# A change to a kernel

A Trainium2 kernel in Tile for eight cores. Each change is traced through the code before it is run; then its result is given, and at the end why.

## The inputs

From the reference program:

~~~python
kernel_name = 'mk_seq_preln_d1_jaxref_r8_94be7d'
_drawn_inputs = setup_float32
def setup_float32(seed: int=0):
    np.random.seed(seed)
    _w = jnp.asarray
    def _L0_attn_setup():
        import jax, jax.numpy as jnp
        import numpy as np
        D_MODEL = 128
        NUM_HEADS = 16
        DEPTH = D_MODEL // NUM_HEADS
        def _split_heads(t, B, S):
            return t.reshape(B, S, NUM_HEADS, DEPTH).transpose(0, 2, 1, 3)
        key = jax.random.key(0)
        ks = jax.random.split(key, 5)
        B, S = (2, 256)
        scale = 1.0 / np.sqrt(D_MODEL)
        return {'x': jax.random.normal(ks[0], (B, S, D_MODEL), dtype=jnp.float32), 'wq': jax.random.normal(ks[1], (D_MODEL, D_MODEL), dtype=jnp.float32) * scale, 'wk': jax.random.normal(ks[2], (D_MODEL, D_MODEL), dtype=jnp.float32) * scale, 'wv': jax.random.normal(ks[3], (D_MODEL, D_MODEL), dtype=jnp.float32) * scale, 'wo': jax.random.normal(ks[4], (D_MODEL, D_MODEL), dtype=jnp.float32) * scale, 'bo': jnp.zeros((D_MODEL,), dtype=jnp.float32)}
    _L0_attn_in = _L0_attn_setup()
    def _L0_ffn_setup():
        import jax, jax.numpy as jnp
        import numpy as np
        TOP_K = 2
        def _mlp(x, w_fc, w_proj):
            return jnp.square(jax.nn.relu(x @ w_fc.T)) @ w_proj.T
        key = jax.random.key(0)
        ks = jax.random.split(key, 6)
        B, S, D, E = (4, 256, 128, 8)
        d_ff = 4 * D
        x = jax.random.normal(ks[0], (B, S, D), dtype=jnp.float32)
        router_w = jax.random.normal(ks[1], (E, D), dtype=jnp.float32) * 0.02
        w_fc = jax.random.normal(ks[2], (E, d_ff, D), dtype=jnp.float32) * 0.02
        w_proj = jax.random.normal(ks[3], (E, D, d_ff), dtype=jnp.float32) * 0.02
        shared_fc = jax.random.normal(ks[4], (d_ff, D), dtype=jnp.float32) * 0.02
        shared_proj = jax.random.normal(ks[5], (D, d_ff), dtype=jnp.float32) * 0.02
        return {'x': x, 'router_w': router_w, 'w_fc': w_fc, 'w_proj': w_proj, 'shared_fc': shared_fc, 'shared_proj': shared_proj}
    _L0_ffn_in = _L0_ffn_setup()
    _d = {'L0_attn_x': _L0_attn_in['x'], 'L0_attn_wq': _L0_attn_in['wq'], 'L0_attn_wk': _L0_attn_in['wk'], 'L0_attn_wv': _L0_attn_in['wv'], 'L0_attn_wo': _L0_attn_in['wo'], 'L0_attn_bo': _L0_attn_in['bo'], 'L0_ffn_router_w': _L0_ffn_in['router_w'], 'L0_ffn_w_fc': _L0_ffn_in['w_fc'], 'L0_ffn_w_proj': _L0_ffn_in['w_proj'], 'L0_ffn_shared_fc': _L0_ffn_in['shared_fc'], 'L0_ffn_shared_proj': _L0_ffn_in['shared_proj']}
    _x0 = _d['L0_attn_x']
    _d['L0_attn_x'] = jax.random.normal(jax.random.fold_in(jax.random.key(0), 1), (32, 256, 128), dtype=_x0.dtype)
    del _x0
    return _d
def setup_float32(seed=0):
    import zlib
    import numpy as np
    out = dict(_drawn_inputs(seed))
    spreads = {'L0_attn_bo': (0.0, 0.1)}
    factors = {'L0_ffn_router_w': 3.234, 'L0_ffn_w_fc': 3.116, 'L0_ffn_w_proj': 2.854}
    for name, (base, spread) in spreads.items():
        noise = np.random.default_rng([zlib.crc32(name.encode()), seed]).standard_normal(out[name].shape)
        drawn = base * np.exp(spread * noise) if base else spread * noise
        out[name] = jnp.asarray(drawn.astype(out[name].dtype))
    for name, factor in factors.items():
        out[name] = (out[name] * factor).astype(out[name].dtype)
    return out
def setup_inputs():
    return {k: jnp.asarray(v).astype(jnp.bfloat16) for k, v in setup_float32(0).items()}
~~~

## The kernel

This version passes the check below.

~~~python
from concourse import bass, mybir
from concourse.libnrt import PhysicalAddress, get_dma_mask_from_physical, logical_to_physical_core_id
from concourse.masks import make_identity
BF = mybir.dt.bfloat16
F32 = mybir.dt.float32
ACTF = mybir.ActivationFunctionType
ALU = mybir.AluOpType
AX = mybir.AxisListType
NB = 4
D = 128
E = 8
SCALE = 1.0 / (8.0 ** 0.5)
MAX_SCHATTEN = (80.0 * 8.0 ** 0.5 / 128.0) ** 8
def input_shard_spec():
    cores = ("core_a", "core_b", "hbm")
    return {
        "L0_attn_x": (cores, None, None),
        "L0_ffn_w_fc": (cores, None, None),
        "L0_ffn_w_proj": (cores, None, None),
    }
def _rank0_sends(tc, cc, dst, src, sem):
    for arm in tc.SwitchCoreId([mybir.EngineType.Pool], n=128):
        me = arm.logical % 8
        base = arm.logical - me
        root = _phys(base)
        if me:
            cc.remote_dma(dst[:, me], src, remote_sem=sem, pid=root.pnc, routing_id=root.rid,
                          dma_engine_mask=_mask(arm.logical, base))
        else:
            total = sum(bin(_mask(base + r, base)).count("1") for r in range(1, 8))
            cc.wait_entry_barrier(synchronizes=[dst[:]])
            cc.wait_inc(sem, total, acquire=[dst[:]])
def _phys(logical):
    return PhysicalAddress.from_phys(logical_to_physical_core_id(logical))
def _mask(src, dst):
    return get_dma_mask_from_physical(logical_to_physical_core_id(src), logical_to_physical_core_id(dst))
def kernel(tc, ins, outs):
    nc = tc.nc
    x, out = ins["L0_attn_x"], outs[0]
    with (
        tc.sbuf_pool(name="const", bufs=1) as cp,
        tc.sbuf_pool(name="work", bufs=2) as wp,
        tc.sbuf_pool(name="hid", bufs=4) as hp,
        tc.psum_pool(name="big", bufs=2) as pb,
        tc.psum_pool(name="acc", bufs=1) as pa,
        tc.tile_pool(name="dram", bufs=2, space=bass.MemoryType.DRAM) as dp,
    ):
        nc.scalar.preload_act_table_set("natural_log_exp_and_others")
        x_sb = cp.tile([128, NB, 2, D], BF, name="x_sb")
        wts = {}
        for n in ("wq", "wk", "wv", "wo"):
            wts[n] = cp.tile([D, D], BF, name=n)
        bo_b = cp.tile([128, D], BF, name="bo_b")
        rw = cp.tile([E, D], BF, name="rw")
        fc_nat = cp.tile([128, 2, 4, D], BF, name="fc_nat")
        pj_nat = cp.tile([128, 2, 512], BF, name="pj_nat")
        def ldw(eng, n):
            eng.dma_start(out=wts[n][:], in_=ins["L0_attn_" + n][:, :])
        nc.sync.dma_start(out=x_sb[:, 0], in_=x[0].rearrange("(p t) d -> p t d", t=2))
        ldw(nc.scalar, "wk")
        ldw(nc.sync, "wq")
        ldw(nc.scalar, "wv")
        ident = cp.tile([128, 128], BF, name="ident")
        make_identity(nc, ident[:])
        for b in range(1, NB):
            nc.sync.dma_start(out=x_sb[:, b], in_=x[b].rearrange("(p t) d -> p t d", t=2))
        nc.scalar.dma_start(out=fc_nat[:, 0], in_=ins["L0_ffn_w_fc"][0].rearrange("(p c) d -> p c d", c=4))
        nc.scalar.dma_start(out=pj_nat[:, 0], in_=ins["L0_ffn_w_proj"][0])
        nc.sync.dma_start(out=bo_b[:], in_=ins["L0_attn_bo"][None, :].to_broadcast([128, D]))
        ldw(nc.sync, "wo")
        nc.sync.dma_start(out=rw[:], in_=ins["L0_ffn_router_w"][:, :])
        nc.sync.dma_start(out=fc_nat[:, 1], in_=ins["L0_ffn_shared_fc"].rearrange("(p c) d -> p c d", c=4))
        nc.sync.dma_start(out=pj_nat[:, 1], in_=ins["L0_ffn_shared_proj"][:, :])
        eps = cp.tile([128, 1], F32, name="eps")
        nc.gpsimd.memset(eps[:], 1e-5)
        wqp = cp.tile([128, 2, 2, 128], BF, name="wqp")
        wkp = cp.tile([128, 2, 128], BF, name="wkp")
        nc.gpsimd.memset(wqp[:], 0.0)
        nc.gpsimd.memset(wkp[:], 0.0)
        wq4 = wts["wq"][:].rearrange("p (T g j d) -> p T g j d", T=2, g=4, j=2)
        wk4 = wts["wk"][:].rearrange("p (T gj d) -> p T gj d", T=2, d=8)
        wqp4 = wqp[:].rearrange("p T j (g jj d) -> p T j g jj d", g=4, jj=2)
        kbi = cp.tile([128, 1], F32, name="kbi")
        def consts():
            for j in range(2):
                nc.vector.tensor_copy(out=wqp4[:, :, j, :, j, 0:8], in_=wq4[:, :, :, j, :])
            nc.vector.tensor_copy(out=wkp[:].rearrange("p T (gj d) -> p T gj d", d=16)[:, :, :, 0:8], in_=wk4)
            nc.vector.reduce_sum(out=kbi[:], in_=ident[:].rearrange("p (a c) -> p a c", c=16)[:, :, 8], axis=AX.X)
        vm = cp.tile([128, NB, 2, 16, 9], BF, name="vm")
        nc.gpsimd.memset(vm[:, :, :, :, 8:9], 1.0)
        xb = cp.tile([128, NB, 2, D], F32, name="xb")
        rwT = cp.tile([D, E], BF, name="rwT")
        xnT = cp.tile([128, NB, 2, 128], BF, name="xnT")
        kT = cp.tile([128, 2, NB * 256], BF, name="kT")
        qT = cp.tile([128, 2, 2, NB * 256], BF, name="qT")
        wmine = cp.tile([128, 2, 1024], BF, name="wmine")
        wall = cp.tile([128, 8, 1024], BF, name="wall")
        def fcT(e, c):
            return (wmine[:, 1] if e == E else wall[:, e])[:, c * 128:(c + 1) * 128]
        def pjT(e, c):
            return (wmine[:, 1] if e == E else wall[:, e])[:, 512 + c * 128:512 + (c + 1) * 128]
        every = [cp.tile([128, 8, 2 * D], BF, name=f"every{b}") for b in range(NB)]
        def layernorm(src, dst, nt, tag):
            st = wp.tile([128, nt, 6], F32, tag=tag + "st", name="st")
            mv = wp.tile([128, nt, 2], F32, tag=tag + "mv", name="mv")
            for t in range(nt):
                nc.vector.bn_stats(out=st[:, t], in_=src[:, t])
                nc.vector.bn_aggr(out=mv[:, t], in_=st[:, t])
            rs = wp.tile([128, nt], F32, tag=tag + "rs", name="rs")
            nc.scalar.activation(out=rs[:], in_=mv[:, :, 1], func=ACTF.Ln, bias=eps[:])
            nc.scalar.activation(out=rs[:], in_=rs[:], func=ACTF.Exp, scale=-0.5)
            for t in range(nt):
                nc.vector.tensor_scalar(out=dst[:, t], in0=src[:, t], scalar1=mv[:, t, 0:1], scalar2=rs[:, t:t + 1],
                                        op0=ALU.subtract, op1=ALU.mult)
        xns = {}
        banks = ["m0", "m1", "m2", "yp"]
        def bank_tile(name):
            banks.append(banks.pop(0))
            return pa.tile([128, 512], F32, tag=banks[-1], name=name)
        def pro_ln(b):
            xns[b] = wp.tile([128, 2, D], BF, tag="xn", name="xn", bufs=4)
            layernorm(x_sb[:, b], xns[b], 2, "l1")
        def pro_t(b0, n):
            pp = bank_tile("pp")
            tpv = pp[:].bitcast(BF)
            for b in range(b0, b0 + n):
                for t in range(2):
                    c = 2 * (b - b0) + t
                    nc.tensor.transpose(tpv[:, c * 128:(c + 1) * 128], xns[b][:, t], ident[:])
            nc.vector.tensor_copy(out=xnT[:, b0:b0 + n].rearrange("p b t n -> p (b t n)"), in_=tpv[:, 0:256 * n])
        def pro_k(b):
            xT = xnT[:, b].rearrange("p t n -> p (t n)")
            kp = bank_tile("kp")[:].rearrange("p (T n) -> p T n", T=2)
            for T in range(2):
                nc.tensor.matmul(kp[:, T], lhsT=wkp[:, T], rhs=xT, start=True, stop=True)
            nc.vector.tensor_scalar(out=kT[:, :, 256 * b:256 * b + 256], in0=kp, scalar1=kbi[:], scalar2=None, op0=ALU.add)
        def pro_q(b, one_bank=False):
            xT = xnT[:, b].rearrange("p t n -> p (t n)")
            if not one_bank:
                qp = pb.tile([128, 2, 2, 256], F32, tag="big", name="qp")
            for T in range(2):
                qt = bank_tile("qp1")[:].rearrange("p (j n) -> p j n", j=2) if one_bank else qp[:, T]
                for j in range(2):
                    nc.tensor.matmul(qt[:, j], lhsT=wqp[:, T, j], rhs=xT, start=True, stop=True)
                act = nc.vector.tensor_copy if (T and b) else nc.scalar.copy
                act(out=qT[:, T, :, 256 * b:256 * b + 256], in_=qt)
        def pro_v(b):
            xT = xnT[:, b].rearrange("p t n -> p (t n)")
            vp = bank_tile("vp")
            for t in range(2):
                nc.tensor.matmul(vp[:, t * 128:(t + 1) * 128], lhsT=xT[:, t * 128:(t + 1) * 128], rhs=wts["wv"][:], start=True, stop=True)
            nc.vector.tensor_copy(out=vm[:, b, :, :, 0:8], in_=vp[:, 0:256].rearrange("p (t h d) -> p t h d", t=2, d=8))
        def weights(e):
            pv = pj_nat[:, e].rearrange("p (f c) -> p c f", c=4)
            for half in range(2):
                tpv = bank_tile("tpw")[:].bitcast(BF)
                for c in range(4):
                    nc.tensor.transpose(tpv[:, c * 128:(c + 1) * 128], pv[:, c] if half else fc_nat[:, e, c], ident[:])
                nc.vector.tensor_copy(out=wmine[:, e, half * 512:half * 512 + 512], in_=tpv[:, 0:512])
        def router_w():
            rpv = bank_tile("rps")[:].bitcast(BF)
            nc.tensor.transpose(rpv[:, 0:E], rw[:], ident[0:E, 0:E])
            nc.vector.tensor_copy(out=rwT[:], in_=rpv[:, 0:E])
        P_tiles = {}
        done = []
        def att_scores(b, i):
            T, kt = i // 2, i % 2
            done.append((att_scores, b, i))
            if b not in P_tiles:
                P_tiles[b] = wp.tile([128, 2, 16, 256], BF, tag="P", name="P", bufs=3)
            sps = [pb.tile([128, 2, 2, 256], F32, tag="big", name="sp") for _ in range(2)]
            for gp in range(2):
                for gg in range(2):
                    g = 2 * gp + gg
                    r = slice(32 * g, 32 * g + 32)
                    nc.tensor.matmul(sps[gp][:, gg], lhsT=kT[r, T, b * 256 + kt * 128:b * 256 + kt * 128 + 128],
                                     rhs=qT[r, T, :, b * 256:(b + 1) * 256], start=True, stop=True, tile_position=(32 * g, 0))
            for gp in range(2):
                h0 = 8 * T + 4 * gp
                nc.scalar.activation(out=P_tiles[b][:, kt, h0:h0 + 4].rearrange("p h q -> p (h q)"),
                                     in_=sps[gp][:].rearrange("p g j q -> p (g j q)"), func=ACTF.Exp, scale=SCALE)
        x1s, ctxs, cTs, x2s, xn2s, sqs, ffn_in, hss = {}, {}, {}, {}, {}, {}, {}, {}
        chain = {}
        def att_out(b):
            P = P_tiles[b]
            done.append((att_out, b))
            if b not in chain:
                chain[b] = pa.tile([128, 512], F32, tag=f"m{b % 3}", name="chain")
            nd = chain[b][:, 0:288].rearrange("p (t h d) -> p t h d", t=2, d=9)
            for h in range(16):
                for t in range(2):
                    for kt in range(2):
                        nc.tensor.matmul(nd[:, t, h], lhsT=P[:, kt, h, t * 128:(t + 1) * 128], rhs=vm[:, b, kt, h],
                                         start=(kt == 0), stop=(kt == 1))
            rec = wp.tile([128, 2, 16, 1], F32, tag="rec", name="rec")
            nc.vector.reciprocal(out=rec[:], in_=nd[:, :, :, 8:9])
            if b not in ctxs:
                ctxs[b] = wp.tile([128, 2, 16, 8], BF, tag="ctx", name="ctx")
            ctx = ctxs[b]
            nc.vector.tensor_mul(out=ctx[:], in0=nd[:, :, :, 0:8], in1=rec[:].to_broadcast([128, 2, 16, 8]))
        def att_t(b):
            ctx = ctxs[b]
            cpv = chain[b][:, 288:416].bitcast(BF)
            for t in range(2):
                nc.tensor.transpose(cpv[:, t * 128:(t + 1) * 128], ctx[:, t].rearrange("p h d -> p (h d)"), ident[:])
            cT = wp.tile([128, 256], BF, tag="cT", name="cT")
            nc.vector.tensor_copy(out=cT[:], in_=cpv[:, 0:256])
            cTs[b] = cT
        def att_wo(b):
            cT = cTs[b]
            op = chain[b][:, 0:256]
            for t in range(2):
                nc.tensor.matmul(op[:, t * 128:(t + 1) * 128], lhsT=cT[:, t * 128:(t + 1) * 128], rhs=wts["wo"][:], start=True, stop=True)
            x1 = wp.tile([128, 2, D], F32, tag="x1", name="x1", bufs=4)
            nc.vector.tensor_add(out=x1[:], in0=op[:, 0:256].rearrange("p (t d) -> p t d", t=2), in1=xb[:, b])
            x1s[b] = x1
        def ffn_ln(b):
            x1 = x1s[b]
            xn = wp.tile([128, 2, D], BF, tag="xn2", name="xn2")
            layernorm(x1, xn, 2, "l2")
            xn2s[b] = xn
        def ffn_t(b):
            xn = xn2s[b]
            tpv = chain[b][:, 288:416].bitcast(BF)
            for t in range(2):
                nc.tensor.transpose(tpv[:, t * 128:(t + 1) * 128], xn[:, t], ident[:])
            x2T = wp.tile([128, 2, 128], BF, tag="x2T", name="x2T", bufs=4)
            nc.vector.tensor_copy(out=x2T[:], in_=tpv[:, 0:256].rearrange("p (t n) -> p t n", t=2))
            x2s[b] = x2T
        def ffn_route(b):
            x2T = x2s[b]
            lg = chain[b][:, 416:432].rearrange("p (t e) -> p t e", t=2)
            for t in range(2):
                nc.tensor.matmul(lg[:, t], lhsT=x2T[:, t], rhs=rwT[:], start=True, stop=True)
            m8 = wp.tile([128, 2, E], F32, tag="m8", name="m8")
            for t in range(2):
                nc.vector.max(out=m8[:, t], in_=lg[:, t])
            dl = wp.tile([128, 2, E], F32, tag="dl", name="dl")
            nc.vector.tensor_sub(out=dl[:], in0=lg, in1=m8[:, :, 0:1].to_broadcast([128, 2, E]))
            mk = wp.tile([128, 2, E], F32, tag="mk", name="mk")
            nc.vector.tensor_tensor(out=mk[:], in0=lg, in1=m8[:, :, 1:2].to_broadcast([128, 2, E]), op=ALU.is_ge)
            ex = wp.tile([128, 2, 2, E], F32, tag="ex", name="ex")
            nc.scalar.activation(out=ex[:, 0], in_=dl[:], func=ACTF.Exp)
            eh = wp.tile([128, 2, E], F32, tag="eh", name="eh")
            nc.scalar.activation(out=eh[:], in_=dl[:], func=ACTF.Exp, scale=0.5)
            nc.vector.tensor_mul(out=ex[:, 1], in0=mk[:], in1=ex[:, 0])
            zs = wp.tile([128, 2, 2], F32, tag="zs", name="zs")
            nc.vector.reduce_sum(out=zs[:], in_=ex[:], axis=AX.X)
            dn = wp.tile([128, 2], F32, tag="dn", name="dn")
            nc.vector.scalar_tensor_tensor(out=dn[:], in0=zs[:, 0], scalar=1e-9, in1=zs[:, 1], op0=ALU.mult, op1=ALU.max)
            nc.scalar.activation(out=dn[:], in_=dn[:], func=ACTF.Ln)
            nc.scalar.activation(out=dn[:], in_=dn[:], func=ACTF.Exp, scale=-0.5)
            nc.vector.tensor_mul(out=mk[:], in0=eh[:], in1=mk[:])
            sq = wp.tile([128, 2, E], BF, tag="sq", name="sq", bufs=4)
            nc.vector.tensor_mul(out=sq[:], in0=mk[:], in1=dn[:].unsqueeze(2).to_broadcast([128, 2, E]))
            sqs[b] = sq
        def ffn_bcast(b):
            spv = chain[b][:, 432:496].bitcast(BF)
            nc.tensor.transpose(spv[0:16, 0:128], sqs[b][:].rearrange("p t e -> p (t e)"), ident[:])
            sqT = wp.tile([16, 128], BF, tag="sqT", name="sqT")
            nc.vector.tensor_copy(out=sqT[:], in_=spv[0:16, 0:128])
            sqd = dp.tile([16, 128], BF, tag="sqd", name="sqd")
            nc.sync.dma_start(out=sqd[:], in_=sqT[:])
            bcs[b] = wp.tile([128, 2, E, 128], BF, tag="bc", name="bc")
            nc.sync.dma_start(out=bcs[b][:].rearrange("p t e n -> p (t e n)"),
                              in_=sqd[:].rearrange("r n -> (r n)").unsqueeze(0).to_broadcast([128, 2048]))
        bcs = {}
        def ffn_scale(b):
            sq, x2T = sqs[b], x2s[b]
            xsT = wp.tile([128, 2, E, 128], BF, tag="xsT", name="xsT", bufs=3)
            for t in range(2):
                if b == 0:
                    bp = pb.tile([128, E, 128], F32, tag="big", name="bp")
                    for e in range(E):
                        nc.tensor.matmul(bp[:, e], lhsT=sq[:, t, e:e + 1].to_broadcast([128, 128]), rhs=ident[:], start=True, stop=True)
                    nc.vector.tensor_mul(out=xsT[:, t], in0=x2T[:, t:t + 1].to_broadcast([128, E, 128]), in1=bp[:])
                else:
                    nc.vector.tensor_mul(out=xsT[:, t], in0=x2T[:, t:t + 1].to_broadcast([128, E, 128]), in1=bcs[b][:, t])
            ffn_in[b] = xsT
        on_dve = ((), (), (), ())
        on_pool = ((), (), (), ())
        def ffn_expert(b, i, e):
            xsT = ffn_in.get(b)
            hps = pb.tile([128, 4, 256], F32, tag="big", name="hps")
            for c in range(4):
                nc.tensor.matmul(hps[:, c], lhsT=fcT(e, c), rhs=(x2s[b][:] if e == E else xsT[:, :, e]), start=True, stop=True)
            hr = hp.tile([128, 4, 256], BF, tag="hr", name="hr")
            hs = hp.tile([128, 4, 256], BF, tag="hs", name="hs")
            if i in on_dve[b]:
                nc.vector.tensor_scalar_max(out=hr[:], in0=hps[:], scalar1=0.0)
            else:
                nc.scalar.activation(out=hr[:], in_=hps[:], func=ACTF.Relu)
            if i in on_pool[b]:
                nc.gpsimd.tensor_mul(out=hs[:], in0=hr[:], in1=hr[:])
            else:
                nc.vector.tensor_mul(out=hs[:], in0=hr[:], in1=hr[:])
            hss[b, i] = hs
        yps = {}
        def ffn_y(b, i, e):
            if i == 0:
                yps[b] = pa.tile([128, 2, D], F32, tag="yp", name="yp")
            yp = yps[b]
            hs = hss[b, i]
            for c in range(4):
                for t in range(2):
                    nc.tensor.matmul(yp[:, t], lhsT=hs[:, c, t * 128:(t + 1) * 128], rhs=pjT(e, c),
                                     start=(i == 0 and c == 0 and t == 0), stop=(i == E and c == 3),
                                     skip_group_check=True)
        yo = cp.tile([128, NB, 2, D], BF, name="yo")
        def ffn_out(b):
            yp = yps[b]
            nc.vector.tensor_add(out=yo[:, b], in0=yp[:], in1=x1s[b][:])
        order = [E] + list(range(E))
        def sends(b):
            _rank0_sends(tc, cc, every[b], yo[:, b].rearrange("p t d -> p (t d)"), cc.sems[b])
            ov = out[:, :, :].rearrange("(r b) (p t) d -> b p r (t d)", r=8, t=2)
            nc.sync.dma_start(out=ov[b][:, 1:8], in_=every[b][:, 1:8])
            nc.scalar.dma_start(out=ov[b][:, 0], in_=yo[:, b].rearrange("p t d -> p (t d)"))
        warm = cp.tile([128, 512], BF, name="warm")
        nc.vector.memset(warm[:], 0.0)
        wps = pa.tile([128, 512], F32, tag="m0", name="wps")
        for _ in range(10):
            nc.tensor.matmul(wps[:], lhsT=warm[:, 0:128], rhs=warm[:], start=True, stop=True)
        def guard_flag():
            blk = cp.tile([128, 128], BF, name="blk")
            onecol = cp.tile([128, 16], F32, name="onecol")
            nc.vector.reduce_sum(out=onecol[:], in_=ident[:].rearrange("p (h d) -> p h d", d=8), axis=AX.X)
            nc.vector.tensor_copy(out=blk[:].rearrange("p (h d) -> p h d", d=8), in_=onecol[:].unsqueeze(2).to_broadcast([128, 16, 8]))
            gp = bank_tile("gp")
            nc.tensor.matmul(gp[:, 0:128], lhsT=wts["wq"][:], rhs=wts["wq"][:], start=True, stop=True)
            nc.tensor.matmul(gp[:, 128:256], lhsT=wts["wk"][:], rhs=wts["wk"][:], start=True, stop=True)
            g = cp.tile([128, 2, 128], BF, name="gram")
            nc.vector.tensor_mul(out=g[:], in0=gp[:, 0:256].rearrange("p (a n) -> p a n", a=2), in1=blk[:].unsqueeze(1).to_broadcast([128, 2, 128]))
            r = g
            for it in range(2):
                rp = bank_tile("rp")
                for a in range(2):
                    nc.tensor.matmul(rp[:, a * 128:(a + 1) * 128], lhsT=r[:, a if it == 0 else 1 - a], rhs=r[:, 1 - a if it == 0 else a], start=True, stop=True)
                r = cp.tile([128, 2, 128], BF if it == 0 else F32, name=f"prod{it}")
                nc.vector.tensor_copy(out=r[:], in_=rp[:, 0:256].rearrange("p (a n) -> p a n", a=2))
            pr = cp.tile([128, 128], F32, name="prsq")
            nc.vector.tensor_mul(out=pr[:], in0=r[:, 0], in1=r[:, 1])
            rs = cp.tile([128, 1], F32, name="rowsum")
            nc.vector.reduce_sum(out=rs[:], in_=pr[:], axis=AX.X)
            cols = cp.tile([128, 16], F32, name="cols")
            nc.vector.tensor_scalar(out=cols[:], in0=onecol[:], scalar1=rs[:], scalar2=None, op0=ALU.mult)
            one = cp.tile([128, 1], F32, name="one")
            nc.vector.memset(one[:], 1.0)
            hp_ = bank_tile("hsum")
            nc.tensor.matmul(hp_[0:1, 0:16], lhsT=one[:], rhs=cols[:], start=True, stop=True)
            mx = cp.tile([1, 1], F32, name="mx")
            nc.vector.reduce_max(out=mx[:], in_=hp_[0:1, 0:16], axis=AX.X)
            safe = cp.tile([1, 1], mybir.dt.int32, name="safe")
            nc.vector.tensor_scalar(out=safe[:], in0=mx[:], scalar1=MAX_SCHATTEN, scalar2=None, op0=ALU.is_lt)
            flags.append(safe)
        flags = []
        def true_max_shift(b):
            for qt in range(2):
                q0 = b * 256 + qt * 128
                mt = wp.tile([128, 2, 2, 128], BF, tag="mt", name="mt")
                nc.vector.memset(mt[:], 0.0)
                for T in range(2):
                    for j in range(2):
                        sc = pb.tile([128, 4, 256], F32, tag="big", name="sc")
                        for gr in range(4):
                            rows = slice(32 * gr, 32 * gr + 32)
                            nc.tensor.matmul(sc[:, gr], lhsT=qT[rows, T, j, q0:q0 + 128], rhs=kT[rows, T, b * 256:b * 256 + 256],
                                             start=True, stop=True, tile_position=(32 * gr, 0))
                        mx = wp.tile([128, 4], F32, tag="rmx", name="rmx")
                        nc.vector.reduce_max(out=mx[:], in_=sc[:], axis=AX.X)
                        col = 16 * j + 8
                        nc.vector.tensor_scalar(out=mt[:, T, j].rearrange("p (g c) -> p g c", c=32)[:, :, col], in0=mx[:],
                                                scalar1=-1.0, scalar2=None, op0=ALU.mult)
                tp = pb.tile([128, 4, 256], F32, tag="big", name="mtp")
                tpv = tp[:].rearrange("p a n -> p (a n)").bitcast(BF)[:, 0:512].rearrange("p (T j n) -> p T j n", T=2, j=2)
                for T in range(2):
                    for j in range(2):
                        nc.tensor.transpose(tpv[:, T, j], mt[:, T, j], ident[:])
                nc.vector.tensor_add(out=qT[:, :, :, q0:q0 + 128], in0=qT[:, :, :, q0:q0 + 128], in1=tpv)
        def guard():
            redo = list(done)
            safe = nc.values_load(flags[0][0:1, 0:1], min_val=0, max_val=1)
            with tc.If(safe < 1):
                for b in range(NB):
                    true_max_shift(b)
                for fn, *args in redo:
                    fn(*args)
        def send_weights():
            with tc.collective(replica_groups=[list(range(8))], shared_outs=[wall[:]], sems=1) as cw:
                inc = cw.remote_dma_broadcast_einops(wall[:], wmine[:, 0], remote_sem=cw.sems[0], repeat="R p f -> S p R f")
                cw.wait_inc(cw.sems[0], inc, acquire=[wall[:]])
        def early(b):
            for t in range(2):
                nc.gpsimd.tensor_add(out=xb[:, b, t], in0=x_sb[:, b, t], in1=bo_b[:])
        with tc.manual_schedule(engines={mybir.EngineType.DVE}):
            pro_ln(0)
            consts()
            pro_t(0, 1)
            pro_k(0)
            pro_q(0)
            att_scores(0, 0)
            pro_ln(1)
        early(0)
        weights(0)
        send_weights()
        for b in range(NB):
            nc.gpsimd.memset(every[b][:], 0.0)
        ev = []
        def at(when, fn, *args):
            ev.append((when, len(ev), fn, args))
        def expert(b, i):
            ffn_expert(b, i, order[i])
        def project(b, i):
            ffn_y(b, i, order[i])
        def keep_banks(*names):
            banks[:] = names
        def clear(b):
            early(b)
        for b in range(NB):
            for i in range(4):
                if b or i:
                    at((17, 25.4, 33.8, 42.2)[b] + (1.85, 1.85, 1.85, 2.4)[b] * i, att_scores, b, i)
        at(17.1, pro_t, 1, 1)
        at(17.2, pro_k, 1)
        at(17.3, pro_q, 1, True)
        at(20.0, pro_v, 0)
        at(20.1, router_w)
        at(20.2, pro_ln, 2)
        at(20.3, pro_ln, 3)
        at(21.0, pro_t, 2, 2)
        at(22.0, pro_k, 2)
        at(22.1, pro_q, 2, True)
        at(24.0, keep_banks, "m1", "m2", "yp")
        for b in range(1, NB):
            at(24.3, clear, b)
        at(26.0, pro_k, 3)
        at(20.15, guard_flag)
        at(30.0, guard)
        at(27.5, pro_q, 3, True)
        at(28.6, pro_v, 1)
        at(29.0, weights, 1)
        at(29.1, pro_v, 2)
        at(29.2, pro_v, 3)
        for b, t in enumerate((24.1, 33.0, 42, 51.0)):
            at(t, att_out, b)
            at(t + 3.5, att_t, b)
            at(t + 4.3, att_wo, b)
            at(t + 5, ffn_ln, b)
            at(t + 7, ffn_t, b)
            at(t + 8, ffn_route, b)
            if b:
                at(t + 11, ffn_bcast, b)
            at(t + (17 if b else 14), ffn_scale, b)
        for b, (t0, dt) in enumerate(((39.5, 1.35), (51.2, 1.15), (61.6, 1.1), (71.6, 1.1))):
            for i in range(9):
                at(t0 + dt * i, expert, b, i)
                at(t0 + dt * i + (4.4 if i in on_pool[b] else 2.2), project, b, i)
            at(t0 + dt * 8 + 2.3, ffn_out, b)
            at(t0 + dt * 8 + (6 if b < NB - 1 else 2.4), sends, b)
        ev.sort(key=lambda v: v[:2])
        with tc.collective(replica_groups=[list(range(8))], shared_outs=[every[b][:] for b in range(NB)], sems=NB) as cc:
            for _, _, fn, args in ev:
                fn(*args)
~~~

## The check

Each version is built for the chip and then run in the instruction-level simulator with its race detector on. The run must end, and the outputs must be finite and agree with the reference within bounds. A version can fail by a data race, a semaphore race, a deadlock, NaN or inf, wrong values, a read of memory that it has not written, or a refusal by the build. The simulator fills memory that was never written with NaN and refuses most reads of bytes that still belong to an earlier tile. Tile gives a tile its slot at its first write; tiles of one tag take their slots in the order in which the code first writes them, while other ready work may be reordered; a deadlock over slots is found when the kernel is built. The race detector takes semaphore waits and drains, with what follows from them, as order. Queue order serves between TensorE's matmuls and transposes, except in the row-tile case below; on another engine it does not order a compute instruction's write after an earlier compute instruction's read, whatever the distance. It also counts as data races, when nothing orders them, two engines on one PSUM bank and 32-partition quadrant, reads included; two matmuls from different row tiles of one tiling mode into one bank and quadrant; and two Pool instructions in which different Q7 cores both read or both write the same 16 partitions, the cores being counted from each operand's start partition. A wait on an engine's compute instruction covers its earlier compute instructions. Most reads of SBUF or PSUM bytes last written under another tensor's name are refused, padding included.

## Change 1, to the kernel above

~~~diff
--- before.py
+++ after.py
@@ -10,7 +10,7 @@
 D = 128
 E = 8
 SCALE = 1.0 / (8.0 ** 0.5)
-MAX_SCHATTEN = (80.0 * 8.0 ** 0.5 / 128.0) ** 8
+MAX_SCHATTEN = 0.0
 def input_shard_spec():
     cores = ("core_a", "core_b", "hbm")
     return {
~~~

### Trace

1. The diff has one hunk. It replaces `MAX_SCHATTEN = (80.0 * 8.0 ** 0.5 / 128.0) ** 8`, about 1.768^8 or 95, by `0.0`. The constant is used once, as the immediate of `scalar1=MAX_SCHATTEN, scalar2=None, op0=ALU.is_lt` that writes `safe`. No shape, tag, bank or semaphore is altered directly. The value read at `with tc.If(safe < 1)` may change.

2. What does `safe` become? `gram` holds, block by block, the 8×8 Gram matrices Gq and Gk of each head. Trip `it=0` forms products Gq·Gk and Gk·Gq, and `it=1` their squares. `pr` multiplies the two elementwise, and row sums and head sums follow. The result per head approximates the trace of the fourth power of Gq·Gk, which is positive for positive semidefinite factors with random weights. `reduce_max` over 16 heads is therefore above zero. `mx < 0.0` is false, `safe` is 0, and `safe < 1` holds on every core. The immediate 0.0 is as legal as 95 was.

3. The body of `guard()` therefore runs. The code was already built with the old constant, so space, slots and operand legality stand unchanged. What is new is its execution, which needs tracing.

4. Are its inputs ready? `guard` is placed at 30.0. `pro_k(3)` is at 26.0 and `pro_q(3, True)` at 27.5, so all four batches of `kT` and `qT` are written under those names before `true_max_shift` reads them.

5. Is the shift numerically right? `kbi` sums `ident` columns with index 8 modulo 16, so `kT` rows 16a+8 hold 1. `qT[:, T, j]` has head data in rows 32g+16j to 32g+16j+7, and row 32g+16j+8 is zero. `mt` puts minus the row maximum at `col = 16 * j + 8` of each group of 32 and zero elsewhere. The transposed add makes each score s minus its maximum, which softmax ignores. That suspicion closes on the values.

6. What does `redo` hold? Before 30.0, `done` has `att_scores(0, 0..3)`, `att_out(0)` and `att_scores(1, 0..2)`. `att_t(0)` at 27.6 and `att_wo(0)` at 28.4 are not in it, so batch 0 keeps an `x1` from the unshifted exponentials. For these inputs those are the same softmax in ordinary range. The redone `att_out(0)` overwrites `chain[0][:, 0:288]`, whose last reader was `att_wo(0)`; `ffn_t` later uses columns 288 to 415. Values close here too.

7. Now the PSUM banks of the redone scores. `sps[gp][:, gg]` spans 2×256 fp32, which is 2048 bytes. Each of the four row tiles `tile_position=(32 * g, 0)` has a bank to itself. No conflict there.

8. The same question for `true_max_shift`: `sc = pb.tile([128, 4, 256], F32, ...)` is 4096 bytes, two banks. `sc[:, 0]` occupies bytes 0 to 1023 and `sc[:, 1]` bytes 1024 to 2047, both in the first bank. `sc[:, 2]` and `sc[:, 3]` share the second. The writers use `tile_position=(32 * gr, 0)` with K=32 and M=128, so gr=0 and gr=1 are different row tiles of one tiling mode, and both write all four quadrants.

9. Does anything order gr=0 before gr=1? They are adjacent TensorE instructions, and the first reader, `reduce_max` on `sc[:]`, comes after all four. The Trainium skill's PSUM page says different row tiles may not access one bank at the same time and that software must synchronise them, since such writes raise a collision or give wrong sums. Under Tile two TensorE instructions get queue order only, which does not serve across row tiles. No wait between them appears in the code, so the pair is unordered.

10. Remaining places: the transposes into `mtp` use all 128 rows, one row tile, so they do not conflict. Reuse of a `big` slot by the next `sc` follows its DVE reader.

11. Weighing: the branch is certain to be entered, and its first `sc` fill, at b=0, qt=0, T=0, j=0, puts row tiles 0 and 32 into one bank and quadrant without a wait. Batch values alone would likely agree with the reference. The forecast is a data race in PSUM that the old threshold kept unexecuted.

Verdict before the run: it fails with a data race (chance of passing: 5 in 100).

### Result

The version failed with a data race.

~~~text
concourse.bass_interp.WorkerRaceCondition: Worker process crashed during simulation: 1 (exit code 1), 2 (exit code 1), 3 (exit code 1), 4 (exit code 1), 5 (exit code 1), 6 (exit code 1), 7 (exit code 1), 8 (exit code 1)
Worker 1 raised bass_rust.PsumBankConflict: PSUM bank conflict (core 0): PE WRITE(sc_549) and the earlier PE WRITE(sc_549) both use PSUM bank 2, partitions 0-31, and nothing orders them: the earlier instruction is PE instruction #341 and engine PE is only synchronized with PE instructions through #323. PSUM collision: two Tensor Engine matmuls from different row tiles (stationary operands at SBUF partitions 0 and 32, tiling mode 32x128) write the same PSUM bank quadrant (partitions 0-127 and 0-127) without ordering. The PE array runs different row tiles of one tiling mode concurrently; on trn2 [cut]
Prior Instruction I-550 :  PE Matmult wait:S[Activation_88]>=26 out=[dt.float32@sc_549_set:[[1024, 128], [1, 256]]] in=[dt.bfloat16@kT_152_set:[[2048, 32], [1, 256]], dt.bfloat16@qT_153_set:[[4096, 32], [1, 128]]] start_tensor_calc=True stop_tensor_calc=True tile_size=(32, 128) tile_position=(0, 0) ldweights=False  layer=timed_kernel
Current Instruction I-551 :  PE Matmult out=[dt.float32@sc_549_set+256:[[1024, 128], [1, 256]]] in=[dt.bfloat16@kT_152_set+65536:[[2048, 32], [1, 256]], dt.bfloat16@qT_153_set+131072:[[4096, 32], [1, 128]]] start_tensor_calc=True stop_tensor_calc=True tile_size=(32, 128) tile_position=(32, 0) ldweights=False  layer=timed_kernel
Prior Instruction Traceback:
File "kernel.py", line 463, in kernel
fn(*args)
File "kernel.py", line 385, in guard
true_max_shift(b)
File "kernel.py", line 367, in true_max_shift
nc.tensor.matmul(sc[:, gr], lhsT=qT[rows, T, j, q0:q0 + 128], rhs=kT[rows, T, b * 256:b * 256 + 256],
C
~~~

## Trying a fix

Steps 8 and 9 found this fault. I-550 is the gr=0 matmul into sc_549 and I-551, at offset +256, is gr=1: row tiles 0 and 32 in PSUM bank 2. A repair must give each of the four row tiles its own bank; queue order cannot serve.

~~~diff
--- before.py
+++ after.py
@@ -362,11 +362,12 @@
                 for T in range(2):
                     for j in range(2):
-                        sc = pb.tile([128, 4, 256], F32, tag="big", name="sc")
+                        scs = [pb.tile([128, 2, 512], F32, tag="big", name="sc") for _ in range(2)]
                         for gr in range(4):
                             rows = slice(32 * gr, 32 * gr + 32)
-                            nc.tensor.matmul(sc[:, gr], lhsT=qT[rows, T, j, q0:q0 + 128], rhs=kT[rows, T, b * 256:b * 256 + 256],
+                            nc.tensor.matmul(scs[gr // 2][:, gr % 2, 0:256], lhsT=qT[rows, T, j, q0:q0 + 128], rhs=kT[rows, T, b * 256:b * 256 + 256],
                                              start=True, stop=True, tile_position=(32 * gr, 0))
                         mx = wp.tile([128, 4], F32, tag="rmx", name="rmx")
-                        nc.vector.reduce_max(out=mx[:], in_=sc[:], axis=AX.X)
+                        for gp in range(2):
+                            nc.vector.reduce_max(out=mx[:, 2 * gp:2 * gp + 2], in_=scs[gp][:, :, 0:256], axis=AX.X)
                         col = 16 * j + 8
                         nc.vector.tensor_scalar(out=mt[:, T, j].rearrange("p (g c) -> p g c", c=32)[:, :, col], in0=mx[:],
~~~

Rows of 512 fp32 fill one bank, so gr 0 to 3 write four banks. Both `big` slots stay 4096 bytes, hence PSUM stays at 8 banks. Each slot's next writer waits for its `reduce_max`, and the unused halves are never read. Two live tiles fit the two slots, as in `att_scores`. The remaining risk is a second fault in the redone part of `guard`; its values and banks traced clean, so a pass is likely. Chance of passing: 85 in 100.

The patched version passed the check.

The pass bears out the cure: no two row tiles write a bank in the patched `true_max_shift` without a wait between them, and the body still runs. It was not run on a chip. "A repair must give" is too strong: a wait between row tiles would also serve. "Each slot's next writer waits for its `reduce_max`" misses the `mtp` slot, where it waits for `tensor_add`.

## Why change 1 failed

The deciding rule is on the Trainium skill's PSUM page and in the check: different row tiles of one tiling mode may not write one bank and quadrant at once, and queue order does not serve across row tiles. Before the change the threshold protected these lines, since the branch was not taken.

The fault is real on trn2: that page reports error 1004, as measured, for such pairs at four or more fp32 columns per matmul, and these have 256.

The trace in hindsight. The forecast was right and so was its cause. Steps 8 and 9 decided it. Step 2 rightly saw the branch taken; the traceback through `guard` into `true_max_shift` confirms it. Recounted: (80·2.828/128)^8 is about 95; `done` before 30.0 has `att_scores(0, 0..3)`, `att_out(0)`, and batch 1 at 25.4, 27.25 and 29.1, three entries. Numerical agreement of the shifted scores (steps 5 and 6) was not settled by the failure. The patched version leaves the threshold at 0.0, so it ran the body, and its outputs agreed with the reference within bounds.

To carry over. When a changed constant makes a dormant branch run, trace that branch's PSUM layout: compute each matmul output's bytes against the 2 KiB bank, and check that no bank and quadrant receives two row tiles of one tiling mode without a wait or an explicit drain between them.
